# A change to a kernel

A Trainium2 kernel in raw Bass. Each change is traced through the code before it is run; then its result is given, and at the end why.

## The inputs

From the reference program:

~~~python
kernel_name = 'mk_hybrid_d1_jaxref_r8_848a8b'
~~~

The reference program's inputs, by name, type and shape:

~~~text
L0_attn_a_x: float32 [4, 512, 256]
L0_attn_a_Wq: float32 [256, 256]
L0_attn_a_bq: float32 [256]
L0_attn_a_Wk: float32 [64, 256]
L0_attn_a_bk: float32 [64]
L0_attn_a_Wv: float32 [64, 256]
L0_attn_a_bv: float32 [64]
L0_attn_a_Wo: float32 [256, 256]
L0_attn_a_bo: float32 [256]
L0_attn_b_Wq: float32 [256, 256]
L0_attn_b_Wk: float32 [256, 256]
L0_attn_b_Wv: float32 [256, 256]
L0_attn_b_Wo: float32 [256, 256]
L0_attn_b_lambda_q1: float32 [8]
L0_attn_b_lambda_k1: float32 [8]
L0_attn_b_lambda_q2: float32 [8]
L0_attn_b_lambda_k2: float32 [8]
L0_attn_b_subln_weight: float32 [16]
L0_ffn_Wg: float32 [16, 256]
L0_ffn_W1: float32 [16, 176, 256]
L0_ffn_W3: float32 [16, 176, 256]
L0_ffn_W2: float32 [16, 256, 176]
L0_ffn_Ws1: float32 [352, 256]
L0_ffn_Ws3: float32 [352, 256]
L0_ffn_Ws2: float32 [256, 352]
~~~

## The kernel

This version passes the check below. Parts that the changes do not touch are left out, as marked.

~~~python
from contextlib import ExitStack
import math
import numpy as np
import concourse.bass as bass
from concourse import mybir
F32 = mybir.dt.float32
BF16 = mybir.dt.bfloat16
I32 = mybir.dt.int32
ACT = mybir.ActivationFunctionType
ALU = mybir.AluOpType
X = mybir.AxisListType.X
ds = bass.ds
P = 128
B, T, E = 4, 512, 256
TB = T // P
NT = B * TB
CE = E // P
G = 8
# ... lines 19 to 36 left out
RING = 8
SCALE = float(D) ** -0.5
# ... lines 39 to 41 left out
NE, INTER, SHARED = 16, 176, 352
TOPK = 4
TH = NT // 2
NJ = 72
PLAIN = 64
MIXED = NJ - PLAIN
MIX = tuple(range(29, NJ, 6))
MR = 4
MIX_AT = (8, 16, 26, 34) + tuple(j + 12 for j in MIX[:4])
ROUND = 1.5 * 2 ** 23
HALF = P // 2
NP = NJ + MIXED
ROWS = NT * P
# ... lines 55 to 64 stand in the diff
LATE_FIRST = 12
assert (ROWS * TOPK + NE * (HALF - 1)) // HALF <= 2 * NJ <= 2 * P and NJ % XR == 0 and XR == 2 * B
assert ROWS * TOPK // P <= PLAIN and NE <= 2 * MIXED and MIXED == len(MIX) <= XR
assert all(j % 2 == 1 and j >= EARLY for j in MIX)
assert EARLY * P <= EARLY_T * P * TOPK - NE * (P - 1)
# ... lines 70 to 80 left out
def build(nc, ins, out):
    ctx = ExitStack()
    with ctx:
        def sb(name, shape, dt=F32):
            return ctx.enter_context(nc.sbuf_tensor(name, shape, dt))
        def sem(name):
            return ctx.enter_context(nc.semaphore(name))
        x_sb = sb("x_sb", [P, NT, E])
        y_sb = sb("y_sb", [P, NT, EW])
        o_v = 2 * G * NT * 32
        o_p = o_v + G * NT * 34
        o_x = CE * NE * 2 * INTER
        o_s = o_x + NT * E
        o_g = o_s + 2 * CE * SHARED + 3 * E
        o_w = o_g + XR * EW
        arena = sb("arena", [P, max(o_p + RING * 1024, o_w + 1792 + 2 * INTER)])
        px = arena[:, 0:2048].rearrange("p (i t) -> p i t", i=4)
        pswap = arena[:, 2048:4096].rearrange("p (i t) -> p i t", i=4)
        parts = arena[:, 4096:7168].bitcast(BF16).rearrange("p (i a t) -> p i a t", i=4, a=3)
        rot = arena[:, 7168:8192].rearrange("p (a t) -> p a t", a=2)
        v_all = arena[:, o_v:o_p].rearrange("p (g t c) -> p g t c", g=G, t=NT)
        p_ring = arena[:, o_p:o_p + RING * 1024].rearrange("p (r c) -> p r c", r=RING)
        w13 = arena[:, 0:o_x].rearrange("p (c e i) -> p c e i", c=CE, e=NE)
        xnT_all = arena[:, o_x:o_s].rearrange("p (c t) -> p c t", c=CE)
# ... lines 105 to 112 stand in the diff
        hs2 = hs[:, 256:384].rearrange("p (h i) -> p h i", h=2)
        hsT = arena[:, o_w + 1408:o_w + 1792].rearrange("p (c t) -> p c t", c=3)
        gate = arena[:, o_w + 1792:o_w + 1792 + 2 * INTER].rearrange("p (h i) -> p h i", h=2)
        spare = arena[:, o_w:o_w + 2048]
# ... lines 117 to 122 left out
        def part(start, width):
            return scratch[:, start:start + width]
        oT_sb = part(960, T)
# ... lines 126 to 142 left out
        rs = sb("rs", [P, 2, TB * 16])
        xn = sb("xn", [P, TB, E])
# ... lines 145 to 151 stand in the diff
        bv = sb("bv", [P, 64])
        bo = sb("bo", [P, E])
# ... lines 154 to 161 stand in the diff
        sx = part(256, TH * NE).rearrange("p (t e) -> p t e", t=TH)
        slot = part(384, NT * NE).rearrange("p (t e) -> p t e", t=NT)
        s1 = part(640, 3 * TH).rearrange("p (a t) -> p a t", a=3)
        gm = part(664, TH * 4).rearrange("p (t g) -> p t g", t=TH)
        g4 = part(696, 2 * TH * 16).rearrange("p (a t i j) -> p a t i j", a=2, t=TH, i=4)
        g1 = part(952, 3 * TH * 4).rearrange("p (a t g) -> p a t g", a=3, t=TH)
        tot = part(1256, 8 * NE).rearrange("p (a e) -> p a e", a=8)
        own = part(1384, 3 * NE).rearrange("p (a e) -> p a e", a=3)
        own1 = part(1432, 8)
        nt = part(1048, 4 * NE).rearrange("p (a e) -> p a e", a=4)
        slot_f = part(1112, NT * TOPK).rearrange("p (t k) -> p t k", t=NT)
        ord1 = part(1176, 4 * NE).rearrange("p (a e) -> p a e", a=4)
        ordc = part(1240, 8)
        pick = part(1256, NT * TOPK * NE).rearrange("p (t k e) -> p t k e", t=NT, k=TOPK)
        top_i = part(2280, TH * 8).bitcast(mybir.dt.uint32).rearrange("p (t k) -> p t k", t=TH)
        top_f = part(2344, TH * TOPK).rearrange("p (t k) -> p t k", t=TH)
        top = sb("top", [P, NT, 8])
# ... lines 179 to 189 stand in the diff
        place1 = sb("place1", [P, 2, 2 * MIXED], BF16)
        mix = [part(MIX_W * i, MIX_W) for i in range(2)] + [y_flat[:, MIX_W * i:MIX_W * i + MIX_W] for i in range(2)]
        zero = hw[:, 0, 0:EW]
# ... lines 193 to 199 stand in the diff
        o_ps = ctx.enter_context(nc.psum_tensor("o_ps", [P, 512], F32))
        t_ps = ctx.enter_context(nc.psum_tensor("t_ps", [P, 512], F32))
        t_bf = t_ps[:, :].bitcast(BF16)
        ident_f = c_f[:, 0:128]
        o = 128
        low4 = c_f[:, o:o + 16]
        low16 = c_f[:, o + 16:o + 272]
        o += 272
        tiles_i = c_f[:, o:o + NP]
        tiles_1 = c_f[:, o + NP:o + NP + 2 * MIXED]
# ... lines 210 to 218 stand in the diff
        ident_b = c_b[:, 0:128]
        mask_h = c_b[:, 384:640]
        upper = c_b[:, 640:768]
        ones = c_b[:, 768:896]
        def out_ps(t):
            return st_ps[:, t % 2, t // 2 % 2 * 512:t // 2 % 2 * 512 + E]
# ... lines 225 to 227 left out
        def sm(name):
            if name not in S:
                S[name] = sem(name)
            return S[name]
# ... lines 232 to 238 left out
        def first_units(s, b, k):
            if s == "a":
                first = (0, 1, 2, 3, 4, 5, 6, 7, 8, 9, 10, 11, 12, 14, 15, 16, 18)
                k += 8 * (b - 2)
                return range(first[k], first[k + 1]) if k >= 0 else range(0)
# ... lines 244 to 257 left out
        def mix_w2(i):
            return mix[i][:, 2 * CE * INTER:2 * CE * INTER + E]
        def mix_late(i):
            return mix[i][64:64 + INTER - P, 2 * CE * INTER + E:MIX_W]
# ... lines 262 to 268 stand in the diff
        def past(f, n):
            return n if f == "h" else 0
# ... lines 271 to 274 left out
        def turned(s, kind, t):
            return turns.index((kind, t)) + 1 + ahead(s, len(turns))
        def turn_ps(kind, t):
            return t_ps if turns.index((kind, t)) % 2 == 0 else o_ps
        block = ctx.enter_context(nc.Block())
        x_d = ins["x"].rearrange("b (t p) e -> p (b t) e", p=P)
        out_d = out.rearrange("b (t p) e -> p (b t) e", p=P)
# ... lines 282 to 297 left out
        def sp_stacks(sp, s, m, name):
            b, g = m // G, m % G
            for par in range(2):
# ... lines 301 to 310 left out
                for r, rows in ((0, 24), (24, 16), (40, 8)):
                    sp.dma_start(dst[r:r + rows], k[0:rows]).then_inc(sm(name), 16)
        def sp_store_parts(sp, s, b):
            n = BLOCKS[s]
            for i in range(n):
                sp.wait_ge(sm(s + "_lo"), n * b + i + 1)
                if i % 2 == 0:
                    q = q_d[s][b, i // 2].rearrange("a p t -> p a t")
                    for part, a, m in ((0, 0, 3), (1, 3, 2), (2, 5, 1)):
                        sp.dma_start(q[:, a:a + m], parts[:, i, part].unsqueeze(1).to_broadcast([P, m, T]))\
# ... lines 321 to 323 left out
        def sp_attn(sp, s):
# ... lines 325 to 343 left out
            for n in range(SLOT_N - G):
                if n % 4 == 3:
                    sp_move_maxima(sp, s, (n + 1) // 4)
                sp.wait_ge(sm("t_st_done"), 5 * n + 5 + ahead(s, UNITS * SLOT_N))
                sp_stacks(sp, s, n + G, f"in{n % 2}")
# ... lines 349 to 359 stand in the diff
            n = f + "_w"
            sp.dma_start(ws13[:, 0], ins["ws1"].rearrange("(c p) n -> p c n", p=P)).then_inc(sm(n), 16)
# ... lines 362 to 364 left out
            for c in range(CE):
                sp.dma_start(w13[:, c], ins["w13"][c * P:(c + 1) * P]).then_inc(sm(n + "e"), 16)
                rows = min(P, INTER - c * P)
                sp.dma_start(w2[0:rows, c], ins["w2"][:, c * P:c * P + rows, :].rearrange("e p d -> p e d"))\
                    .then_inc(sm(n + "e"), 16)
        def sp_ffn_slots(sp, f):
            def load(j):
                q = j % XR
                if j not in MIX:
                    sp.dma_start(xg[:, q, :], x_slots[ds(row_of(j), P), :]).then_inc(sm(f"load{q}"), 16)
                    return
                sp.dma_start(xg[0:HALF, q, :], x_slots[ds(row_of(j), HALF), :]).then_inc(sm(f"load{q}"), 16)
                sp.dma_start(xg[HALF:P, q, :], x_slots[ds(row_of(NJ + MIX.index(j)), HALF), :]).then_inc(sm(f"load{q}"), 16)
            def second_weights(m):
                i = m % MR
                if m >= MR:
                    sp.wait_ge(sm("e_y_mm"), MIX[m - MR] + 1 + past(f, NJ))
                e = sp.value_load(tile_e[0:1, NJ + m:NJ + m + 1], min_val=0, max_val=NE - 1)
                for c in range(CE):
                    sp.dma_start(mix_w13(i)[:, c, :], ins["w13"][c * P:(c + 1) * P, ds(e, 1), :].rearrange("p a i -> p (a i)"))\
                        .then_inc(sm(f"mix{i}"), 16)
# ... lines 386 to 405 stand in the diff
                if j == EARLY:
                    for parity in range(2):
                        sp.wait_ge(sm(f"scat{parity}"), 16 * (NT * TOPK // 2) * (1 + past(f, 1)))
                load(j)
                if j in MIX_AT:
                    second_weights(MIX_AT.index(j))
# ... lines 412 to 416 left out
                    sp.dma_start(late2[:, p % WR, :], ins["w2"][ds(e, 1), P:INTER, :].rearrange("a p d -> p (a d)"))\
                        .then_inc(sm(f"wl{p % WR}"), 16)
# ... lines 419 to 429 stand in the diff
            sp.dma_start(c_f[:], ins["c_f"]).then_inc(sm("consts"), 16)
            for i in range(1, B):
                sp.dma_start(x_sb[:, 4 * i:4 * i + 4, :], x_d[:, 4 * i:4 * i + 4, :]).then_inc(sm(f"x_in{i}"), 16)
            sp.dma_start(y_flat[:, 0:896], ins["c_b"]).then_inc(sm("to_cast"), 16)
# ... lines 434 to 442 left out
            sp_ffn_back(sp, "f")
            sp_attn(sp, "b")
# ... lines 445 to 454 stand in the diff
                pool.tensor_tensor(px[:, i], px[:, i], pswap[:, i], ALU.add).then_inc(sm("a_sum"), 1)
            def rest(i):
# ... lines 457 to 497 left out
        def pool_combine(pool, n):
# ... lines 499 to 501 left out
            yv = y_sb[:, b * TB:(b + 1) * TB, 32 * g:32 * g + 32]
            pool.tensor_tensor(yv.rearrange("p t (h c) -> p t h c", h=2), o5[:, :, :, 0, :], o5[:, :, :, 1, :],
                               ALU.add).then_inc(sm("b_comb"), 1)
# ... lines 505 to 516 stand in the diff
                pool.wait_ge(sm("a_xn"), NT)
            pool.tensor_tensor(x_sb[:, t, :], x_sb[:, t, :], bo[:], ALU.add).then_inc(sm("a_bo"), 1)
# ... lines 519 to 541 left out
        def pool_ffn(pool, f):
            def scatter(n):
                t, k = n // TOPK, n % TOPK
                if n >= 2:
# ... lines 546 to 574 stand in the diff
            for n in range(TH * TOPK, EARLY_T * TOPK + LATE_FIRST):
                scatter(n)
            late = range(EARLY_T * TOPK + LATE_FIRST, NT * TOPK)
# ... lines 578 to 582 left out
        def _(pool):
            pool.memset(zero, 0.0).then_inc(sm("zeroed"), 1)
# ... lines 585 to 690 left out
        def act_seam(act, s, f):
# ... lines 692 to 694 left out
            def norm(t):
                if t in NORMS:
                    act.wait_ge(sm("e_rstd"), NORMS.index(t) + 1 + past(f, len(NORMS) - 1))
# ... lines 698 to 713 left out
        def act_ffn(act, f):
            for k in range(3 * B):
# ... lines 716 to 718 left out
                act.activation(sil[0:m, k % 2, :], st_ps[0:m, k % 2, 0:512], ACT.Silu).then_inc(sm("e_sil"), 1)
# ... lines 720 to 750 left out
        def dve_stats(dve, section, t):
            n = NT * section + t
            dve.bn_stats(bst[:, n % 2, :], x_sb[:, t, :]).then_inc(sm("st_chain"), 1)
            dve.wait_ge(sm("st_chain"), n + 1)
            dve.bn_aggr(mv[:, t, :], bst[:, n % 2, :]).then_inc(sm("stats"), 1)
# ... lines 756 to 812 left out
        def dve_piece_a(dve, b, k):
# ... lines 814 to 821 left out
            if k == 6 and b == 0:
                dve.wait_ge(sm("to_cast"), 16)
                dve.tensor_copy(c_b[:], y_flat[:, 0:896]).then_inc(sm("cast"), 1)
# ... lines 825 to 836 left out
        def dve_lambda_sums(dve):
# ... lines 838 to 840 left out
            dve.tensor_reduce(lam[:, 0:2], lamv[:].rearrange("p (a c) d -> p a c d", c=2)[:, :, 0, :], X, ALU.add)\
# ... lines 842 to 856 left out
        def dve_prologue(dve, s):
            if s == "a":
# ... lines 859 to 861 left out
                dve_x_stats(dve, 1)
                dve.wait_ge(sm("consts"), 16)
# ... lines 864 to 870 stand in the diff
                dve.wait_ge(sm("b_w"), 112)
                dve_lambda_sums(dve)
# ... lines 873 to 879 stand in the diff
                        dve_piece_a(dve, b, k)
                    else:
# ... lines 882 to 890 left out
        def dve_max(dve, s, m, u, at):
            hp, h0 = m // 4, HG * (m % 4)
            pr0 = h0 // 2
            to = nm[:, hp % 2]
            src = pair_ps[:, at]
            dve.wait_ge(sm("t_s_done"), SPAIRS * m + u + 1 + ahead(s, SPAIRS * SLOT_N))
            if u < 2:
                dst = to[:, 3, :].rearrange("p (par pr) -> p par pr", par=2)[:, :, pr0 + u]
# ... lines 899 to 901 left out
            else:
                dst = to[:, 1, :].rearrange("p (par pr) -> p par pr", par=2)[:, :, pr0:pr0 + 2]
                src = src.rearrange("p a (j k) -> p a j k", j=2)
            dve.tensor_reduce(dst, src, X, ALU.max, negate=not 2 <= u < 4).then_inc(sm("t_max_done"), 1)
        def dve_maxima(dve, s, hp):
            def to(i):
                return nm[:, hp % 2, i, :].rearrange("p (par pr) -> p pr par", par=2)
            dve.wait_ge(sm("t_max_done"), (4 * hp + 4) * SPAIRS + ahead(s, SPAIRS * SLOT_N))
            dve.tensor_reduce(to(2), bm2[:, :, 0:3].rearrange("p (pr par) k -> p pr par k", par=2), X, ALU.max,
                              negate=True)
            dve.tensor_scalar(to(0), bm2[:, :, 3].rearrange("p (pr par) -> p pr par", par=2), -1.0, None, ALU.mult)\
# ... lines 913 to 965 left out
        def dve_prepare(dve, t):
            y = y_sb[:, t, 0:E].rearrange("p (h c) -> p h c", h=16)
            dve.tensor_tensor(y, y, ss[:, t, :].unsqueeze(2).to_broadcast([P, 16, 16]), ALU.mult).then_inc(sm("b_y"), 1)
# ... lines 969 to 975 left out
        def dve_out_x(dve, s, t):
# ... lines 977 to 979 left out
            dve.tensor_tensor(x_sb[:, t, :], x_sb[:, t, :], out_ps(t), ALU.add).then_inc(sm(s + "_out_x"), 1)
            dve.wait_ge(sm(s + "_out_x"), t + 1)
            dve_stats(dve, 1 if s == "a" else 3, t)
        def dve_seam(dve, s):
            if s == "b":
                ch = straight_chain(dve)
                last = ss[:, READY:NT].rearrange("p t h -> p (t h)")
                dve.wait_ge(sm("b_ss"), B * G)
                ch(dve.tensor_scalar(rs[:, 0], last, 1.0 / 16, EPS, ALU.mult, ALU.add))
# ... lines 989 to 1013 stand in the diff
                lg = logits_ps(hf).rearrange("p (t e) -> p t e", t=TH)
                dve.wait_ge(sm("e_lg"), hf + 1 + past(f, 2))
                ch(dve.tensor_reduce(s1[:, 0, :], lg, X, ALU.max))
                dve.tensor_tensor(sx[:], lg, s1[:, 0, :].unsqueeze(2).to_broadcast([P, TH, NE]), ALU.subtract)\
                    .then_inc(sm("e_sx"), 1)
            def scores(hf):
                w = sc[:, hf]
                dve.wait_ge(sm("e_sexp"), hf + 1 + past(f, 2))
                ch(dve.tensor_reduce(s1[:, 1, :], w, X, ALU.add))
                ch(dve.reciprocal(s1[:, 2, :], s1[:, 1, :]))
                ch(dve.tensor_tensor(w, w, s1[:, 2, :].unsqueeze(2).to_broadcast([P, TH, NE]), ALU.mult))
                ch(dve.tensor_reduce(gm[:], w.rearrange("p t (g e) -> p t g e", g=4), X, ALU.max))
                gj = gm[:].unsqueeze(2).to_broadcast([P, TH, 4, 4])
                gi = gm[:].unsqueeze(3).to_broadcast([P, TH, 4, 4])
                l4 = low4.unsqueeze(1).to_broadcast([P, TH, 16])
                f4 = g4[:, 1].rearrange("p t i j -> p t (i j)")
                ch(dve.tensor_tensor(g4[:, 0], gj, gi, ALU.is_gt))
                ch(dve.tensor_tensor(g4[:, 1], gj, gi, ALU.is_equal))
                ch(dve.tensor_tensor(f4, f4, l4, ALU.mult))
                ch(dve.tensor_tensor(g4[:, 0], g4[:, 0], g4[:, 1], ALU.add))
                ch(dve.tensor_reduce(g1[:, 0], g4[:, 0], X, ALU.add))
# ... lines 1035 to 1037 left out
                ch(dve.tensor_tensor(sv, w.rearrange("p t (g e) -> p t g e", g=4),
                                     g1[:, 1].unsqueeze(3).to_broadcast([P, TH, 4, 4]), ALU.mult))
                ch(dve.tensor_tensor(sv, sv, g1[:, 2].unsqueeze(3).to_broadcast([P, TH, 4, 4]), ALU.add))
            def choose(hf):
                n, half = 16 * (hf + past(f, 2)), slice(hf * TH, hf * TH + TH)
# ... lines 1043 to 1048 left out
                ch(dve.tensor_copy(top_f[:], top_i[:, :, 0:TOPK]))
                sh = [P, TH, TOPK, NE]
                ch(dve.tensor_tensor(pick[:, half], top_f[:].unsqueeze(3).to_broadcast(sh),
                                     experts_i.unsqueeze(1).unsqueeze(1).to_broadcast(sh), ALU.is_equal))
                dve.tensor_reduce(taken[:, half, :], pick[:, half].rearrange("p t k e -> p t e k"), X, ALU.max)\
# ... lines 1054 to 1070 left out
            def full_tiles():
                a, r = ord1, ordc
                kpre, single, end, pairs, first, last = (tot[:, i, :] for i in range(6))
# ... lines 1074 to 1089 left out
                ch(dve.tensor_scalar(first, first, 0.5, None, ALU.mult))
                ch(dve.tensor_tensor(last, first, pairs, ALU.add))
                rounded(a[:, 0, :])
                ch(dve.tensor_tensor(a[:, 1, :], a[:, 0, :], first, ALU.add))
                ch(dve.tensor_scalar(a[:, 2, :], last, lane, None, ALU.is_le))
                ch(dve.tensor_scalar(a[:, 3, :], a[:, 1, :], lane, None, ALU.is_le))
                ch(dve.tensor_reduce(r[:, 0:2], a[:, 2:4, :], X, ALU.add))
                ch(dve.tensor_scalar(r[:, 2:3], r[:, 0:1], float(NE - 1), -float(NE), ALU.min, ALU.add))
# ... lines 1098 to 1100 left out
            def pair_units():
                ch(dve.tensor_tensor(ord1[:, 2, :], ord1[:, 2, :], tot[:, 3, :], ALU.mult))
                ch(dve.tensor_reduce(own1[:, 6:7], ord1[:, 2, :], X, ALU.add))
                ch(dve.scalar_tensor_tensor(own1[:, 6:7], own1[:, 6:7], -2.0, lane_unit, ALU.mult, ALU.add))
                ch(dve.tensor_scalar(own1[:, 7:8], ordc[:, 0:1], float(NE), 1000.0, ALU.is_ge, ALU.mult))
            def singles():
                o1 = own1
                ch(dve.tensor_scalar(tot[:, 2, :], nt[:, 0, :], -1.0, None, ALU.add))
                ch(dve.tensor_tensor(own[:], tot[:, 0:3, :], ident_f[:, 0:NE].unsqueeze(1).to_broadcast([P, 3, NE]),
                                     ALU.mult))
                ch(dve.tensor_reduce(o1[:, 0:3], own[:], X, ALU.add))
# ... lines 1112 to 1117 left out
                dve.tensor_scalar(place1[:, 0, :], tiles_1, o1[:, 5:6], o1[:, 2:3], ALU.is_equal, ALU.mult)\
                    .then_inc(sm("e_place"), 1)
                dve.tensor_scalar(place1[:, 1, :], tiles_1, o1[:, 5:6], lane_expert, ALU.is_equal, ALU.mult)\
                    .then_inc(sm("e_place"), 1)
            def places():
# ... lines 1123 to 1125 left out
                ch(dve.tensor_scalar(r[:, 5:6], r[:, 4:5], float(EARLY), lane_late, ALU.min, ALU.subtract))
                ch(dve.tensor_scalar(r[:, 6:7], r[:, 4:5], float(EARLY), r[:, 3:4], ALU.is_lt, ALU.mult))
# ... lines 1128 to 1130 left out
                dve.tensor_scalar(place[:, 0, :], tiles_i, r[:, 7:8], own1[:, 6:7], ALU.is_equal, ALU.mult)\
                    .then_inc(sm("e_place"), 1)
# ... lines 1133 to 1140 stand in the diff
                ch(dve.tensor_scalar(tile_e[:], ps[:, NP:2 * NP], float(NE), float(NE - 1), ALU.add, ALU.min))
                ch(dve.tensor_scalar(region, ps[:, NP:2 * NP], float(REGION), float(EMPTY), ALU.mult, ALU.add))
                ch(dve.scalar_tensor_tensor(row, ps[:, 0:NP], float(HALF), region, ALU.mult, ALU.add))
                ch(dve.tensor_scalar(slot_id[:], row[:, 0:NJ], lane_slot[f], None, ALU.add))
                ch(dve.tensor_scalar(slot_id[HALF:P, MIX[0]:NJ:6], row[HALF:P, NJ:NP], lane_slot[f][HALF:P], None, ALU.add))
                ch(dve.tensor_copy(first_row[:, 0:NJ], row[:, 0:NJ]))
                dve.tensor_scalar(first_row[:, NJ:NP], row[:, NJ:NP], float(HALF), None, ALU.add).then_inc(sm("e_order"), 1)
            def add_shared(b):
                dve.wait_ge(sm(f + "_hw_used"), 3 * b + 3 + 2)
                for u in range(TB):
                    t = TB * b + u
                    dve.tensor_tensor(x_sb[:, t, :], x_sb[:, t, :],
                                      (t_ps if u < 2 else o_ps)[:, (u % 2) * E:(u % 2) * E + E], ALU.add)\
                        .then_inc(sm("e_z_free"), 1)
            def weigh(k):
# ... lines 1156 to 1158 left out
                dve.tensor_tensor(hw[0:m, k % 2, :], sil[0:m, k % 2, :], st_ps[0:m, k % 2, 512:1024], ALU.mult)\
# ... lines 1160 to 1185 left out
            dve.wait_ge(sm("e_z_free"), NT + past(f, NT))
# ... lines 1187 to 1195 left out
            def turned(p):
                dve.wait_ge(sm("e_h_tr"), p + 1 + past(f, NJ // 2))
                dve.tensor_copy(hsT[:], st_ps[:, 0, 0:384].rearrange("p (c t) -> p c t", c=3))\
                    .then_inc(sm("e_hT_ev"), 1)
            def result(j):
# ... lines 1201 to 1235 stand in the diff
            inner(1)
            for p in range(NJ // 2):
# ... lines 1238 to 1252 left out
        def _(dve):
# ... lines 1254 to 1256 left out
            dve_ffn(dve, "f")
            dve_prologue(dve, "b")
# ... lines 1259 to 1266 stand in the diff
            if t >= 2:
                pe.wait_ge(sm(s + "_xnT"), t - 1)
# ... lines 1269 to 1551 left out
        def pe_ffn(pe, s, f):
# ... lines 1553 to 1565 left out
            def counts(hf):
# ... lines 1567 to 1571 left out
                for t in range(last):
                    first = max(t + 1, hf * TH)
# ... lines 1574 to 1601 left out
            def shared_out(k):
                b, c, m = k // 3, k % 3, SCH[k % 3][1]
                pe.wait_ge(sm(f + "_sil_free"), k + 3)
                if c == 0 and b > 0:
                    pe.wait_ge(sm("e_z_free"), TB * b + past(f, NT))
# ... lines 1607 to 1623 left out
            def turn_in(p):
                for j in (2 * p, 2 * p + 1):
                    pe.wait_ge(sm(f"load{j % XR}"), loaded(f, j))
# ... lines 1627 to 1633 left out
            def first_layer_mixed(j, e):
                m = MIX.index(j)
                pe.wait_ge(sm(f"mix{m % MR}"), 64 * (m // MR + 1 + past(f, MIXED // MR)))
# ... lines 1637 to 1658 left out
            def second_layer_mixed(p, e0, e1):
# ... lines 1660 to 1671 left out
                pe.matmul(st_ps[HALF:P, 1, 512:512 + E], hsT[64:64 + k2, 2, HALF:P], mix_late(i), start=False, stop=True,
                          tile_position=(64, HALF), skip_group_check=True).then_inc(sm("e_y_mm"), 1)
            def second_layer(p, e0, e1):
# ... lines 1675 to 1685 left out
                pe.matmul(st_ps[:, 1, 512:512 + E], hsT[64:64 + k2, 2, :], late2[:, p % WR, :],
# ... lines 1687 to 1713 left out
def tile_ranks():
    plain = [j for j in range(NJ) if j not in MIX]
    return np.array([MIX.index(j) + PLAIN if j in MIX else plain.index(j) for j in range(NJ)])
def constants():
    pos = np.arange(T, dtype=np.float32) + np.float32(1)
    theta = (10000.0 ** (-2.0 * np.arange(D // 2) / D)).astype(np.float32)
    ang = (pos[:, None] * theta[None, :]).astype(np.float32)
    cos, sin = np.cos(ang).T, np.sin(ang).T
    rows = np.arange(P) // 16
    rot = np.concatenate([cos[rows % 4], np.where(rows[:, None] < 4, -sin[rows % 4], sin[rows % 4])], 1)
    i4, i16, r = np.arange(4), np.arange(NE), np.arange(P)
    c_f = np.concatenate([
        np.eye(P),
        np.tile((i4[None, :] < i4[:, None]).reshape(1, -1), (P, 1)),
# ... lines 1728 to 1735 stand in the diff
    mh = np.concatenate([np.where((64 * half + r % 64)[:, None] > r[None, :], MASK, 0.0) for half in range(2)], 1)
    c_b = np.concatenate([np.eye(P), ms, ms, mh, r[:, None] < r[None, :], np.ones((P, P))], 1).astype(np.float32)
    return {"c_f": c_f, "c_b": c_b, "rot": rot.astype(np.float32)}
def stack_rows(blk):
    d, par, gg, pr = np.meshgrid(np.arange(D), np.arange(2), np.arange(4), np.arange(PR), indexing="ij")
    return ((4 * (4 * blk + gg) + 2 * pr + par) * D + d).reshape(-1)
def shared_k_rows():
    d, par, g = np.meshgrid(np.arange(D), np.arange(2), np.arange(G), indexing="ij")
    return (g * D + d).reshape(-1)
def kernel(L0_attn_a_x, L0_attn_a_Wq, L0_attn_a_bq, L0_attn_a_Wk, L0_attn_a_bk, L0_attn_a_Wv, L0_attn_a_bv,
# ... lines 1746 to 1750 left out
    n = np.asarray
    arrays = {
        "x": n(L0_attn_a_x),
        "a_wqkv": np.concatenate([n(L0_attn_a_Wq)[stack_rows(0)].T, n(L0_attn_a_Wk)[shared_k_rows()].T,
                                  n(L0_attn_a_Wq)[stack_rows(1)].T, n(L0_attn_a_Wv).T], 1),
        "a_bqk": np.stack([np.roll(bias, 64 * i) for i in range(2) for bias in
# ... lines 1757 to 1760 left out
        "b_wqkv": np.concatenate([w[stack_rows(i)].T for i in range(2) for w in (n(L0_attn_b_Wq), n(L0_attn_b_Wk))]
                                 + [n(L0_attn_b_Wv).T], 1),
        "b_wo": n(L0_attn_b_Wo).T, "b_g": np.tile(n(L0_attn_b_subln_weight), 8)[:, None],
# ... lines 1764 to 1766 left out
        "w13": np.concatenate([n(L0_ffn_W1).transpose(2, 0, 1), n(L0_ffn_W3).transpose(2, 0, 1)], 2),
# ... lines 1768 to 1771 left out
    arrays = {k: np.ascontiguousarray(v) for k, v in arrays.items()}
    nc = bacc.Bacc("TRN2", target_bir_lowering=False, num_devices=1)
    ins = {k: nc.dram_tensor("in_" + k, v.shape, mybir.dt.from_np(v.dtype), kind="ExternalInput").ap()
           for k, v in arrays.items()}
    out = nc.dram_tensor("out_0", (B, T, E), F32, kind="ExternalOutput").ap()
# ... lines 1777 to 1779 left out
~~~

## The check

Each version is built for the chip and then run in the instruction-level simulator with its race detector on. The run must end, and the outputs must be finite and agree with the reference within bounds. A version can fail by a data race, a semaphore race, a deadlock, NaN or inf, wrong values, a read of memory that it has not written, or a refusal by the build. The simulator fills memory that was never written with NaN and refuses most reads of bytes that still belong to an earlier tile.

## Change 1, to the kernel above

~~~diff
--- before.py
+++ after.py
@@ -55,10 +55,10 @@
 REGION = ROWS
 EMPTY = NE * REGION
 SLOT_ROWS = EMPTY + 4 * P
-EW = E + 2 * TOPK + 1
+EW = E + 3 * TOPK
 MIX_W = 2 * CE * INTER + 2 * E
-ACCS = 3
 XR = 8
+Y_ROWS = ROWS * TOPK + P * XR
 WR = 6
 EARLY_T = 10
 EARLY = 24
@@ -105,8 +105,7 @@
         ws13 = arena[:, o_s:o_s + 2 * CE * SHARED].rearrange("p (a c r) -> p a c r", a=2, c=CE)
         ws2 = arena[:, o_g - 3 * E:o_g].rearrange("p (c e) -> p c e", c=3)
         xg = arena[:, o_g:o_w].rearrange("p (q e) -> p q e", q=XR)
-        xm = xg[:, :, E:E + 2 * TOPK].rearrange("p q (a k) -> p q a k", a=2)
-        x_row = xg[:, :, E + 2 * TOPK]
+        xm = xg[:, :, E:EW].rearrange("p q (a k) -> p q a k", a=3)
         xgT = arena[:, o_w:o_w + 1024].rearrange("p (a h c t) -> p a h c t", a=2, h=2, c=CE)
         hs = arena[:, o_w + 1024:o_w + 1408]
         hs1 = hs[:, 0:256].rearrange("p (h i) -> p h i", h=2)
@@ -145,7 +144,7 @@
         xnT2 = sb("xnT2", [P, 2, CE, T])
         xnT = xnT2[:, 0]
         yt = xnT2[:, :, :, :].rearrange("p a c t -> p (a c t)").rearrange("p (q e) -> p q e", q=XR)
-        c_f = sb("c_f", [P, 128 + 16 + 256 + NP + 2 * MIXED + 16 + XR + NT + 6])
+        c_f = sb("c_f", [P, 128 + 16 + 256 + NP + 2 * MIXED + 16 + NT * TOPK + XR + 6])
         c_b = sb("c_b", [P, 128 + 256 + 256 + 256], BF16)
         wqkv = sb("wqkv", [P, CE, 768])
         wo = sb("wo", [P, CE, E])
@@ -154,8 +153,8 @@
         gcol = sb("gcol", [P, 1])
         wg = sb("wg", [P, CE, NE])
         y_flat = y_sb[:, :, :].rearrange("p t e -> p (t e)")
-        back = arena[:, o_p:o_p + NT * E].rearrange("p (t e) -> p t e", t=NT)
-        back2 = arena[:, o_p + NT * E:o_p + 2 * NT * E].rearrange("p (t e) -> p t e", t=NT)
+        back = [part.rearrange("p (u k e) -> p u k e", u=TB, k=TOPK) for part in
+                (arena[:, o_p:o_p + T * 8], arena[:, o_p + T * 8:o_p + T * 16], y_flat[:, 0:T * 8], arena[:, o_p:o_p + T * 8])]
         sil = sb("sil", [P, 2, T])
         hw = sb("hw", [P, 2, T])
         sc = part(0, 2 * TH * NE).rearrange("p (a t e) -> p a t e", a=2, t=TH)
@@ -179,11 +178,11 @@
         taken = sb("taken", [P, NT, NE], BF16)
         slot_i = sb("slot_i", [P, NT, TOPK], I32)
         tile_e = sb("tile_e", [P, NP], I32)
-        dest = sb("dest", [P, NP], I32)
+        dest = sb("dest", [P, NJ], I32)
         where_k = sb("where_k", [P, 4, TOPK])
-        where_n = sb("where_n", [P, 2, 4])
+        where_v = sb("where_v", [P, 4, 2, TOPK])
         slot_id = sb("slot_id", [P, NJ])
-        slot_w = sb("slot_w", [P, NJ])
+        slot_w = sb("slot_w", [P, NJ, 2])
         first_row = sb("first_row", [P, NP], I32)
         full = sb("full", [P, 1], BF16)
         place = sb("place", [P, 2, NP], BF16)
@@ -193,7 +192,7 @@
         x_slots = nc.dram_tensor("x_slots", (SLOT_ROWS, EW), F32).ap()
         q_d = {s: nc.dram_tensor("q_" + s, (B, 2, 6, P, T), BF16).ap() for s in "ab"}
         k_d = {s: nc.dram_tensor("k_" + s, (B, BLOCKS[s] - 2, 3, P, T), BF16).ap() for s in "ab"}
-        y_acc = {f: [nc.dram_tensor(f"y_{f}{a}", (ROWS + 4 * P, E), F32).ap() for a in range(ACCS)] for f in "fh"}
+        y_rows = {f: nc.dram_tensor(f"y_{f}", (Y_ROWS, E), F32).ap() for f in "fh"}
         pair_ps = ctx.enter_context(nc.psum_tensor("pair_ps", [P, RINGP, 2, 512], F32))
         st_ps = pair_ps[:, 0:2].rearrange("p r a c -> p r (a c)")
         s_ps = pair_ps[:, 2]
@@ -210,9 +209,9 @@
         o += NP + 2 * MIXED
         experts_i = c_f[:, o:o + NE]
         o += 16
-        nowhere = c_f[:, o:o + XR]
-        rows_i = c_f[:, o + XR:o + XR + NT]
-        o += XR + NT
+        rows_i = c_f[:, o:o + NT * TOPK].rearrange("p (t k) -> p t k", t=NT)
+        nowhere = c_f[:, o + NT * TOPK:o + NT * TOPK + XR]
+        o += NT * TOPK + XR
         lane, lane_late, lane_unit = c_f[:, o:o + 1], c_f[:, o + 1:o + 2], c_f[:, o + 2:o + 3]
         lane_slot = {"f": c_f[:, o + 3:o + 4], "h": c_f[:, o + 4:o + 5]}
         lane_expert = c_f[:, o + 5:o + 6]
@@ -262,7 +261,7 @@
         def row_loads(q, n):
             return sum(1 + (j in MIX) for j in range(q, n, XR))
         def loads(q):
-            return row_loads(q, NJ) + (2 if q % 2 == 0 else 1)
+            return row_loads(q, NJ) + (1 if q % 2 == 0 else 0)
         def loaded(f, j):
             q = j % XR
             return 16 * (row_loads(q, j + 1) + past(f, loads(q)))
@@ -349,11 +348,6 @@
                 for i in range(n, SLOT_ROWS // (4 * P) if s == "a" else 0, SLOT_N - G):
                     sp.dma_start(x_slots[i * 4 * P:(i + 1) * 4 * P, :].rearrange("(a p) e -> p a e", p=P),
                                  zero.unsqueeze(1).to_broadcast([P, 4, EW])).then_inc(sm("cleared"), 16)
-                if s == "a" and n < 22:
-                    f, a = "fh"[n % 2], 0 if n < 2 else 1 if n < 12 else 2
-                    first = ROWS if n < 2 else (n // 2 - 1) % 5 * 4 * P
-                    sp.dma_start(y_acc[f][a][first:first + 4 * P, :].rearrange("(a p) e -> p a e", p=P),
-                                 zero[:, 0:E].unsqueeze(1).to_broadcast([P, 4, E])).then_inc(sm("cleared"), 16)
             sp_move_maxima(sp, s, 2 * B - 1)
         def sp_ffn_weights(sp, f, attn):
             sp.wait_ge(sm("t_p_free"), UNITS * SLOT_N + ahead(attn, UNITS * SLOT_N))
@@ -386,20 +380,12 @@
                 sp.dma_start(mix_w2(i), ins["w2"][ds(e, 1), 0:P, :].rearrange("a p d -> p (a d)")).then_inc(sm(f"mix{i}"), 16)
                 sp.dma_start(mix_late(i), ins["w2"][ds(e, 1), P:INTER, :].rearrange("a p d -> p (a d)"))\
                     .then_inc(sm(f"mix{i}"), 16)
-            def store_x(b):
-                sp.wait_ge(sm("e_z_free"), TB * (b + 1) + past(f, NT))
-                sp.dma_start(y_acc[f][0][b * T:(b + 1) * T, :].rearrange("(t p) e -> p t e", p=P),
-                             x_sb[:, b * TB:(b + 1) * TB, :]).then_inc(sm("acc_x"), 16)
             def row_of(j):
                 return sp.value_load(first_row[0:1, j:j + 1], min_val=0, max_val=SLOT_ROWS - P)
             sp.wait_ge(sm("e_order"), 1 + past(f, 1))
-            for b in range(B - 1):
-                store_x(b)
             for parity in range(2):
                 sp.wait_ge(sm(f"scat{parity}"), 16 * (EARLY_T * TOPK // 2 + past(f, NT * TOPK // 2)))
             for j in range(NJ):
-                if j == 4:
-                    store_x(B - 1)
                 if j >= XR:
                     sp.wait_ge(sm("e_x_tr"), j - XR + 1 + past(f, NJ))
                     sp.wait_ge(sm("e_dest"), (j - XR) // 4 + 1 + past(f, NJ // 4))
@@ -419,11 +405,16 @@
         def sp_ffn_back(sp, f):
             for q in range(XR):
                 sp.wait_ge(sm(f"store{q}"), 16 * (NJ // XR) * (1 + past(f, 1)))
-            sp.wait_ge(sm("store_second"), 16 * MIXED * (1 + past(f, 1)))
+            rows = y_rows[f][0:ROWS * TOPK, :].rearrange("(t p k) e -> p t k e", p=P, k=TOPK)
             for b in range(B):
-                for a, to in ((0, x_sb), (1, back), (2, back2)):
-                    rows = y_acc[f][a][b * T:(b + 1) * T, :].rearrange("(t p) e -> p t e", p=P)
-                    sp.dma_start(to[:, b * TB:(b + 1) * TB, :], rows).then_inc(sm(f"load{2 * b + a % 2}"), 16)
+                if b == B - 1:
+                    sp.wait_ge(sm(f + "_x"), TB)
+                if f == "f":
+                    sp.dma_start(back[b], rows[:, b * TB:(b + 1) * TB]).then_inc(sm(f"load{2 * b}"), 16)
+                else:
+                    for u in (0, 2):
+                        sp.dma_start(back[b][:, u:u + 2], rows[:, b * TB + u:b * TB + u + 2])\
+                            .then_inc(sm(f"load{2 * b + u // 2}"), 16)
         @block.sync
         def _(sp):
             sp.dma_start(x_sb[:, 0:4, :], x_d[:, 0:4, :]).then_inc(sm("x_in0"), 16)
@@ -445,10 +436,10 @@
             sp_ffn_weights(sp, "h", "b")
             sp_ffn_slots(sp, "h")
             sp_ffn_back(sp, "h")
-            for b in range(B):
-                sp.wait_ge(sm("h_x"), (b + 1) * TB)
-                sp.dma_start(out_d[:, b * TB:(b + 1) * TB, :], x_sb[:, b * TB:(b + 1) * TB, :]).then_inc(sm("stored"), 16)
-            sp.wait_ge(sm("stored"), 16 * B)
+            for t in range(0, NT, 2):
+                sp.wait_ge(sm("h_x"), t + 2)
+                sp.dma_start(out_d[:, t:t + 2, :], x_sb[:, t:t + 2, :]).then_inc(sm("stored"), 16)
+            sp.wait_ge(sm("stored"), 16 * NT // 2)
         def pool_rotated(pool, b):
             def add(i):
                 pool.wait_ge(sm("a_t2"), 3 * b + i + 1)
@@ -505,12 +496,10 @@
             pool.wait_ge(sm("b_comb"), n + 1)
             pool.tensor_tensor(osq[:, n % 2], yv, yv, ALU.mult).then_inc(sm("b_sq"), 1)
         def pool_back(pool):
-            pool.wait_ge(sm("back_sum"), TB)
-            for t in range(TB, NT):
-                if t % TB == 0:
-                    for q in (2 * (t // TB), 2 * (t // TB) + 1):
-                        pool.wait_ge(sm(f"load{q}"), 16 * loads(q))
-                pool.tensor_tensor(back[:, t, :], back[:, t, :], back2[:, t, :], ALU.add).then_inc(sm("back_sum"), 1)
+            for b in range(1, B):
+                pool.wait_ge(sm(f"load{2 * b}"), 16 * loads(2 * b))
+                pool.tensor_tensor(back[b][:, :, 0:2, :], back[b][:, :, 0:2, :], back[b][:, :, 2:4, :], ALU.add)\
+                    .then_inc(sm("back_pool"), 1)
         def pool_out_bias(pool, t):
             if t == 0:
                 pool.wait_ge(sm("a_wo"), 32)
@@ -546,29 +535,13 @@
                     pool.wait_ge(sm(f"scat{n % 2}"), 16 * (n // 2 + past(f, NT * TOPK // 2)))
                 pool.indirect_dma_start(x_slots, bass.IndirectOffsetOnAxis(ap=slot_i[:, t, k:k + 1], axis=0),
                                         y_sb[:, t, :], None).then_inc(sm(f"scat{n % 2}"), 16)
-            outs = [(j, h) for j in range(NJ) for h in range(1 + (j in MIX))]
-            def scatter_out(s):
-                if s >= ACCS:
-                    i, h = outs[s - ACCS]
-                    if h == 0:
-                        pool.wait_ge(sm(f"store{i % XR}"), 16 * (i // XR + 1 + past(f, NJ // XR)))
-                    else:
-                        pool.wait_ge(sm("store_second"), 16 * (MIX.index(i) + 1 + past(f, MIXED)))
-                j, h = outs[s]
-                to = j if h == 0 else NJ + MIX.index(j)
-                pool.indirect_dma_start(y_acc[f][s % ACCS], bass.IndirectOffsetOnAxis(ap=dest[:, to:to + 1], axis=0),
-                                        yt[:, j % XR, :], None, compute_op=ALU.add)\
-                    .then_inc(sm(f"store{j % XR}" if h == 0 else "store_second"), 16)
             def result_out(j):
                 pool.wait_ge(sm("e_dest"), j // 4 + 1 + past(f, NJ // 4))
                 pool.wait_ge(sm("e_y_ev"), j + 1 + past(f, NJ))
-                if j == 0:
-                    pool.wait_ge(sm("acc_x"), 16 * B * (1 + past(f, 1)))
-                scatter_out(outs.index((j, 0)))
-                if j in MIX:
-                    scatter_out(outs.index((j, 1)))
+                pool.indirect_dma_start(y_rows[f], bass.IndirectOffsetOnAxis(ap=dest[:, j:j + 1], axis=0),
+                                        yt[:, j % XR, :], None).then_inc(sm(f"store{j % XR}"), 16)
             pool.wait_ge(sm("e_slots"), 1 + past(f, 2))
-            pool.wait_ge(sm("cleared"), 16 * (SLOT_ROWS // (4 * P) + 22))
+            pool.wait_ge(sm("cleared"), 16 * (SLOT_ROWS // (4 * P)))
             for n in range(TH * TOPK):
                 scatter(n)
             pool.wait_ge(sm("e_slots"), 2 + past(f, 2))
@@ -864,7 +837,7 @@
                 dve.wait_ge(sm("a_w"), 64)
             else:
                 for u in range(TB):
-                    dve_back(dve, "f", u)
+                    dve_back(dve, u)
                 dve_rstd(dve, 5, 2, 0, TB)
                 for u in range(TB):
                     dve_ln(dve, s, u)
@@ -873,7 +846,7 @@
             for b in range(B):
                 for k in range(8):
                     if s == "b" and b + 1 < B and k < TB:
-                        dve_back(dve, "f", TB * (b + 1) + k)
+                        dve_back(dve, TB * (b + 1) + k)
                         if k == TB - 1:
                             dve_rstd(dve, 6 + b, 2, TB * (b + 1), TB * (b + 2))
                     if s == "a":
@@ -989,25 +962,41 @@
                 dve_rsqrt(dve, ch, last, rs[:, 0], rs[:, 1])
                 for t in range(READY, NT):
                     dve_prepare(dve, t)
-            dve.tensor_copy(y_sb[:, :, E + 2 * TOPK], rows_i)
+            dve.tensor_copy(y_sb[:, :, E + 2 * TOPK:EW], rows_i)
             for i in range(len(NORMS) - 1):
                 a, c = NORMS[i], NORMS[i + 1]
                 for t in range(a, c):
                     dve_out_x(dve, s, t)
                 dve_seam_rstd(dve, 1 if s == "a" else 3, a, c)
-        def dve_back(dve, f, t):
+        def dve_sum(dve, f, b, u, n):
+            t, part = TB * b + u, back[b][:, u:u + n]
+            done = b * TB + u + n + past(f, NT)
+            dve.tensor_tensor(part[:, :, 0, :], part[:, :, 0, :], part[:, :, 1, :], ALU.add).then_inc(sm("back_sum"), n)
+            dve.wait_ge(sm("back_sum"), done)
+            dve.tensor_tensor(x_sb[:, t:t + n, :], x_sb[:, t:t + n, :], part[:, :, 0, :], ALU.add).then_inc(sm(f + "_x"), n)
+        def dve_back(dve, t):
+            b = t // TB
             if t % TB == 0:
-                for q in (2 * (t // TB), 2 * (t // TB) + 1):
-                    dve.wait_ge(sm(f"load{q}"), 16 * (loads(q) + past(f, loads(q))))
-            if f == "h" or t < TB:
-                dve.tensor_tensor(back[:, t, :], back[:, t, :], back2[:, t, :], ALU.add).then_inc(sm("back_sum"), 1)
-                dve.wait_ge(sm("back_sum"), t + 1 + past(f, NT))
-            else:
-                dve.wait_ge(sm("back_sum"), t + 1)
-            dve.tensor_tensor(x_sb[:, t, :], x_sb[:, t, :], back[:, t, :], ALU.add).then_inc(sm(f + "_x"), 1)
-            if f == "f":
-                dve.wait_ge(sm("f_x"), t + 1)
-                dve_stats(dve, 2, t)
+                if b == 0:
+                    dve.wait_ge(sm("load0"), 16 * loads(0))
+                    dve.tensor_tensor(back[0][:, :, 0:2, :], back[0][:, :, 0:2, :], back[0][:, :, 2:4, :], ALU.add)\
+                        .then_inc(sm("back_half"), 1)
+                    dve.wait_ge(sm("back_half"), 1)
+                else:
+                    dve.wait_ge(sm("back_pool"), b)
+                dve_sum(dve, "f", b, 0, TB)
+                dve.wait_ge(sm("f_x"), TB * (b + 1))
+            dve_stats(dve, 2, t)
+        def dve_last(dve):
+            for b in range(B):
+                for u in (0, 2):
+                    q = 2 * b + u // 2
+                    dve.wait_ge(sm(f"load{q}"), 16 * (loads(q) + row_loads(q, NJ) + 1))
+                    part = back[b][:, u:u + 2]
+                    dve.tensor_tensor(part[:, :, 0:2, :], part[:, :, 0:2, :], part[:, :, 2:4, :], ALU.add)\
+                        .then_inc(sm("back_half"), 1)
+                    dve.wait_ge(sm("back_half"), q + 2)
+                    dve_sum(dve, "h", b, u, 2)
         def dve_ffn(dve, f):
             ch = straight_chain(dve)
             def maxima(hf):
@@ -1133,8 +1122,6 @@
                 dve.tensor_scalar(place[:, 1, :], tiles_i, r[:, 7:8], r[:, 2:3], ALU.is_equal, ALU.mult)\
                     .then_inc(sm("e_place"), 1)
             def order():
-                if f == "f":
-                    ch(dve.tensor_copy(dest[0:HALF, NJ:NP], nowhere[0:HALF]))
                 dve.wait_ge(sm("e_spread"), 1 + past(f, 1))
                 ps = s_ps[:, 1, P:P + 2 * NP]
                 region, row = spare[:, 0:NP], spare[:, NP:2 * NP]
@@ -1201,35 +1188,22 @@
                 dve.wait_ge(sm("e_y_mm"), j + 1 + past(f, NJ))
                 if j >= XR:
                     dve.wait_ge(sm(f"store{j % XR}"), 16 * (j // XR + past(f, NJ // XR)))
-                    if j - XR in MIX:
-                        dve.wait_ge(sm("store_second"), 16 * (MIX.index(j - XR) + 1 + past(f, MIXED)))
-                dve.tensor_scalar(yt[:, j % XR, :], st_ps[:, j % 2, 512:512 + E], slot_w[:, j:j + 1], None, ALU.mult)\
+                dve.tensor_scalar(yt[:, j % XR, :], st_ps[:, j % 2, 512:512 + E], slot_w[:, j, 0:1], None, ALU.mult)\
                     .then_inc(sm("e_y_ev"), 1)
             def where(i, piece):
-                q = 4 * i % XR
-                n = where_n
+                q, four = 4 * i % XR, slice(4 * i, 4 * i + 4)
                 if piece == 0:
                     for j in range(4 * i, 4 * i + 4):
                         dve.wait_ge(sm(f"load{j % XR}"), loaded(f, j))
                     ch(dve.tensor_tensor(where_k[:], xm[:, q:q + 4, 0, :],
-                                         slot_id[:, 4 * i:4 * i + 4].unsqueeze(2).to_broadcast([P, 4, TOPK]), ALU.is_equal))
-                    ch(dve.tensor_tensor(where_k[:], where_k[:], xm[:, q:q + 4, 1, :], ALU.mult))
+                                         slot_id[:, four].unsqueeze(2).to_broadcast([P, 4, TOPK]), ALU.is_equal))
+                    ch(dve.tensor_tensor(where_v[:], xm[:, q:q + 4, 1:3, :],
+                                         where_k[:].unsqueeze(2).to_broadcast([P, 4, 2, TOPK]), ALU.mult))
                 elif piece == 1:
-                    w = slot_w[:, 4 * i:4 * i + 4]
-                    ch(dve.tensor_reduce(w, where_k[:], X, ALU.add))
-                    ch(dve.scalar_tensor_tensor(n[:, 0, :], w, 0.0, nowhere[:, q:q + 4], ALU.is_equal, ALU.mult))
+                    ch(dve.tensor_reduce(slot_w[:, four, :], where_v[:], X, ALU.add))
                 elif piece == 2:
-                    w = slot_w[:, 4 * i:4 * i + 4]
-                    ch(dve.scalar_tensor_tensor(n[:, 1, :], w, 0.0, x_row[:, q:q + 4], ALU.is_gt, ALU.mult))
-                    two = [j for j in MIX if 4 * i <= j < 4 * i + 4]
-                    for j in two:
-                        m, k = NJ + MIX.index(j), j - 4 * i
-                        ch(dve.tensor_tensor(dest[HALF:P, m:m + 1], n[HALF:P, 0, k:k + 1], n[HALF:P, 1, k:k + 1], ALU.add))
-                    put = dve.tensor_tensor(dest[:, 4 * i:4 * i + 4], n[:, 0, :], n[:, 1, :], ALU.add)
-                    for j in two:
-                        ch(put)
-                        put = dve.tensor_copy(dest[HALF:P, j:j + 1], nowhere[HALF:P, 0:1])
-                    put.then_inc(sm("e_dest"), 1)
+                    dve.scalar_tensor_tensor(dest[:, four], slot_w[:, four, 1], float(Y_ROWS), nowhere[:, q:q + 4], ALU.add, ALU.min)\
+                        .then_inc(sm("e_dest"), 1)
             for piece in range(3):
                 where(0, piece)
             inner(0)
@@ -1259,8 +1233,7 @@
             dve_attn(dve, "b")
             dve_seam(dve, "b")
             dve_ffn(dve, "h")
-            for t in range(NT):
-                dve_back(dve, "h", t)
+            dve_last(dve)
         def pe_turn(pe, s, b, u):
             t = TB * b + u
             pe.wait_ge(sm(s + "_xn"), t + 1)
@@ -1728,8 +1701,8 @@
         np.tile((i16[None, :] < i16[:, None]).reshape(1, -1), (P, 1)),
         np.tile(np.concatenate([tile_ranks(), np.arange(PLAIN, NJ), np.arange(MIXED) - 5000 - MIXED + 1,
                                 np.arange(MIXED) - 4000 - MIXED + 1, i16])[None, :], (P, 1)),
-        ROWS + P * (np.arange(XR)[None, :] // ACCS) + r[:, None],
-        P * np.arange(NT)[None, :] + r[:, None],
+        (TOPK * (P * np.arange(NT)[None, :, None] + r[:, None, None]) + np.arange(TOPK) - Y_ROWS).reshape(P, -1),
+        TOPK * ROWS + P * np.arange(XR)[None, :] + r[:, None],
         r[:, None] * np.array([1, 1, 2, 1, 1, 1])[None, :]
         + np.array([0, EARLY, 0, 1, 1 + SLOT_ROWS, -NE])[None, :]], 1).astype(np.float32)
     ms = np.where(r[None, :] > r[:, None], MASK, 0.0)
~~~

### Trace

1. Hunks in order.
 - EW goes 265 to 268, and Y_ROWS = 8192 + 1024 = 9216 is new. ACCS, `x_row`, `where_n`, `acc_x` and `store_second` go.
 - `xm` has three planes.
 - `c_f` is wider. `back` becomes four views. `dest` is [P, 72], `slot_w` [P, 72, 2], and `where_v` is new.
 - `y_acc` becomes `y_rows`, and the `rows_i`/`nowhere` constants change.
 - `loads` counts one back load for even q. Clearing and x stores of `y_acc` go.
 - `sp_ffn_back`, the output stores, `pool_back`, `result_out`, `dve_back`, `dve_last`, `result`, `where` and `constants` are rewritten.

2. Widths. The arena needs o_p = 8192 + 4352 = 12544, and o_p + 8192 = 20736. o_w = 17536 + 8·268 = 19680, plus 1792 + 352 gives 21824 floats. `spare` ends at 21728, inside. `y_flat` has 16·268 = 4288 floats and back[2] takes 4096. `zero` takes 268 of the 512 in `hw`. Growth is about 192 + 192 + 96 + 288 + 128 − 64 = 832 bytes per partition. The total cannot be formed from the printed allocations.

3. Constants. The columns are 128, 16, 256, 80 + 16, 16, then 64 and 8, then 6. The array `(128,16,4).reshape(P,-1)` gives the 64, followed by `nowhere`. The slices read `rows_i` at o and `nowhere` at o + 64, then advance 72. The orders agree, and the width term `NT * TOPK + XR` matches.

4. Does the destination formula hit a bad row? Plane 2 holds 4·(128t+p)+k−9216. `where_k` is 1 only at the matching k, so the reduce gives that number, or 0 without a match. Token 0, k 0: −9216 + 9216 = 0. Last: 8191 − 9216 + 9216 = 8191. No match: 9216, min with 8192 + 128q + p, at most 9215. All are in bounds and exact in fp32. A valid row stays below 8192, so min leaves it. Cleared rows have id 0, while `lane_slot` starts at 1, so they miss.

5. Who writes plane 2? `dve.tensor_copy(y_sb[:, :, E + 2 * TOPK:EW], rows_i)` has shape [P, 16, 4] on both sides, and scatter sends the whole row. Clearing covers 33280/512 = 65 blocks, and pool waits 16·65, which equals all increments once the 22 others are gone. The `zero` source is memset as before.

6. Mixed tiles formerly needed two scatters, because one token could occur in both halves. Destinations are now per (token, k), so one token has two different rows. Lanes without a match have distinct `nowhere` rows. The second half's `slot_id` is still set by the `HALF:P` line in `order`. One DMA therefore names each row once, as the Trainium skill's DMA page demands of a scatter.

7. Do scatters race with each other? Tiles with different q have different spare rows. For j = 8, q = 0 again: DVE waits `store0` ≥ 16 before writing `yt`, pool waits `e_y_ev` ≥ 9, so scatter 0 has landed. The same holds for j = 71 with `store7` ≥ 128. Each store semaphore has one DMA in flight. No accumulate remains, so no read-modify-write is exposed.

8. Are all 8192 rows written before the read? Each pair owns one slot, and processing all tiles was already needed. `sp_ffn_back` waits every `store{q}` ≥ 16·9, doubled in h. The view "(t p k)" gives row (128t+p)·4+k, the same numbering. Nothing reads the spare rows.

9. Load counts. In f, load0, 2, 4 and 6 get one extra increment, and `loads` says one for even q. In h, q = 2b + u//2 covers 0 to 7 once, and `dve_last` waits loads(q) + row_loads(q) + 1. `loaded("h", j)` starts from loads(q). These agree.

10. Does back[3], which reuses back[0], collide? SP waits `f_x` ≥ 4 or `h_x` ≥ 4. The f increment of 4 comes after the add reading back[0]; in h two increments of 2 do the same. Pool starts at b = 1 and touches back[0]'s bytes only after load6. No cycle: batch 0 needs load0, or load0 and load1 in h, issued before that wait.

11. Sum semaphores. f: `back_half` reaches 1; h waits q + 2, so 2 up to 9, each after its own increment. `back_sum` waits 4, 8, 12, 16 in f and 18, 20, …, 32 in h. `back_pool` gives 1, 2, 3. Each partial sum is waited on before its reader, so the stale read of which the VectorE page warns is closed. The same page backs in-order execution for the `bst` reuse: waiting for bn_stats n+1 puts bn_aggr n behind it.

12. The adds carry `then_inc(..., n)` with n = 4 or 2. The skill's quick reference says compute semaphores increment by 1. Nothing printed shows the builder rejecting a larger number, so this stays a risk and not a finding.

13. Is `x_sb` still right without its round trip? `add_shared` sums the shared result into it, and DVE later waits `e_z_free` ≥ NT. The new code adds the four routed rows once: k0+k2 and k1+k3, then both, then x. The old accumulator also held x plus routed rows. A left-out alias of `x_sb` cannot be tested, but a late store_x at j = 4 showed it intact past the first tiles.

14. `y_flat` for back[2]: the mix weights there are read by PE before `e_y_mm`, then `e_y_ev`, then the stores SP awaits. The y_sb scatters were awaited at j = EARLY. Attention b's combine needs DVE results that come after the prologue reads.

15. The `p_ring` bytes under back[3] are read at prologue b = 2, k = 0, on DVE. Attention b writes ring slot 0. For section b the start of the early units is left out. If they start at b = 2 as in section a, their maxima come on DVE behind the sum, which is earlier than the old reads at k = 3.

16. Output: `h_x` rises by 2, eight stores wait 2, 4, …, 16, and the end waits 128 = 16·8. `dest` overwritten in h follows load waits that follow all f stores. Operand shapes in `where` are [P,4,2,4] and reduce to [P,4,2], legal SBUF on DVE.

17. Nothing traced breaks. The riskiest access is the load of back[3] over back[0], closed by `sp.wait_ge(sm(f + "_x"), TB)`. Remaining doubts are the space total, the increments above 1 and the hidden early units. The forecast is a pass.

Verdict before the run: it passes the check (chance of passing: 82 in 100).

### Result

The version passed the check. It also gave the right result on a Trainium2 chip.

## Why change 1 passed

A near version failed with a semaphore race:

~~~text
SemaphoreRace: Pool (I-6212) increments semaphore 179:back_half from 1 to 2 and is not ordered after DVE (I-11315)'s wait for it >= 1, which can be met by DVE (I-11314) (incremented it to 1) and also by this update: on hardware the wait may pass after either.
~~~

From that version to this one:

~~~diff
--- before.py
+++ after.py
@@ -500,5 +500,5 @@
                 pool.wait_ge(sm(f"load{2 * b}"), 16 * loads(2 * b))
                 pool.tensor_tensor(back[b][:, :, 0:2, :], back[b][:, :, 0:2, :], back[b][:, :, 2:4, :], ALU.add)\
-                    .then_inc(sm("back_half"), 1)
+                    .then_inc(sm("back_pool"), 1)
         def pool_out_bias(pool, t):
             if t == 0:
@@ -984,5 +984,5 @@
                     dve.wait_ge(sm("back_half"), 1)
                 else:
-                    dve.wait_ge(sm("back_half"), b + 1)
+                    dve.wait_ge(sm("back_pool"), b)
                 dve_sum(dve, "f", b, 0, TB)
                 dve.wait_ge(sm("f_x"), TB * (b + 1))
@@ -996,5 +996,5 @@
                     dve.tensor_tensor(part[:, :, 0:2, :], part[:, :, 0:2, :], part[:, :, 2:4, :], ALU.add)\
                         .then_inc(sm("back_half"), 1)
-                    dve.wait_ge(sm("back_half"), B + q + 1)
+                    dve.wait_ge(sm("back_half"), q + 2)
                     dve_sum(dve, "h", b, u, 2)
         def dve_ffn(dve, f):
~~~

The easiest thing to break is who may raise `back_half`. In section f, DVE folds batch 0 and Pool folds batches 1 to 3. Pool's fold of batch 1 waits only for its own load, `sm(f"load{2 * b}")`, so nothing places it after DVE's fold of batch 0 or after DVE's wait for it.

The near version let both engines raise `back_half`. Its message says so: the wait for `>= 1` can be met by DVE (I-11314) and also by Pool's update (I-6212). That wait is `dve.wait_ge(sm("back_half"), 1)`. Had Pool's increment met it, DVE could have started `dve_sum` before its own fold of `back[0]` had landed.

This version gives Pool its own counter, `.then_inc(sm("back_pool"), 1)`, and DVE waits `dve.wait_ge(sm("back_pool"), b)` for 1, 2 and 3. `back_half` then has one incrementer, DVE. It reaches 1 in f, and in h the waits `q + 2` run from 2 to 9, each right after its own increment; the near version's `B + q + 1` ran from 5 to 12.

The rule comes from the message: an increment that could also meet a wait must be ordered after that wait or after the increments that the wait counted. The near version on a chip: not run.

The trace in hindsight. The forecast was right. Step 11 decided it: its values 1 and 2 to 9 for `back_half`, and 1, 2, 3 for `back_pool`, recount correctly. It never asked which engine raises each one, which is the point the near version failed on; step 17 named the `back[3]` load as riskiest instead.

Step 11 says: "The same page backs in-order execution". The VectorE page says an op that is not held starts earlier. Strict FIFO for VectorE is stated on the PSUM and TensorE pages, and an in-order queue on the DVE operands page.

Steps 13, 14 and 15 rested partly on left-out lines or inference. The pass settles in the checker step 2's space total, step 12's increments of 4 and 2, and step 15's early units. The chip's right result shows that the increments work there too.

To carry over. When a reduction is split between two engines, list for each semaphore every engine that raises it, and check that no increment by the other engine can meet an earlier wait; matching totals do not show this.
